# A change to a kernel

A Trainium2 kernel in raw Bass. Each change is traced through the code before it is run; then its result is given, and at the end why.

## The inputs

From the reference program:

~~~python
kernel_name = 'mk_vit_tower_postln_d1_tok_img256_r4_991035'
~~~

The reference program's inputs, by name, type and shape:

~~~text
x: float32 [16, 3, 128, 128]
L0_tok_conv_w: float32 [64, 3, 16, 16]
L0_tok_conv_b: float32 [64]
L0_tok_ln_w: float32 [64]
L0_tok_ln_b: float32 [64]
L0_tok_qkv_w: float32 [192, 64]
L0_tok_qkv_b: float32 [192]
L0_tok_proj_w: float32 [64, 64]
L0_tok_proj_b: float32 [64]
L0_tok_ff_w1: float32 [256, 64]
L0_tok_ff_b1: float32 [256]
L0_tok_ff_w2: float32 [64, 256]
L0_tok_ff_b2: float32 [64]
L0_attn_Wq: float32 [64, 64]
L0_attn_bq: float32 [64]
L0_attn_Wk: float32 [64, 64]
L0_attn_bk: float32 [64]
L0_attn_Wv: float32 [64, 64]
L0_attn_bv: float32 [64]
L0_attn_beta: float32 [2]
L0_ffn_ln1_w: float32 [64]
L0_ffn_ln2_w: float32 [64]
L0_ffn_wq: float32 [64, 64]
L0_ffn_wk: float32 [32, 64]
L0_ffn_wv: float32 [32, 64]
L0_ffn_wo: float32 [64, 64]
L0_ffn_router_w: float32 [8, 64]
L0_ffn_w1: float32 [8, 170, 64]
L0_ffn_w2: float32 [8, 64, 170]
L0_ffn_w3: float32 [8, 170, 64]
~~~

## The kernel

This version passes the check below. Parts that the changes do not touch are left out, as marked.

~~~python
import math
from contextlib import ExitStack
import concourse.bass as bass
from concourse import mybir
ALU = mybir.AluOpType
ACT = mybir.ActivationFunctionType
AX = mybir.AxisListType.X
F32 = mybir.dt.float32
F32R = mybir.dt.float32r
BF16 = mybir.dt.bfloat16
P = 128
B, C, IMG, PATCH = 16, 3, 128, 16
GRID = IMG // PATCH
N = GRID * GRID
D = 64
HALF = 64
COLS = B * N * D // P
HC = COLS // 2
KCH = C * PATCH * PATCH // P
W8 = B // 2
HEADS, HD = 8, 8
SLOTS = HEADS // 2
FF = 256
FH, FHD, FKV = 4, 16, 2
NE, HID = 8, 170
REST = HID - P
PER_REST = P // REST
RESTS = -(-NE // PER_REST)
CH = RESTS + NE
UPBUF = 3
def experts_of(chunk):
    if chunk < RESTS:
        return range(chunk * PER_REST, min((chunk + 1) * PER_REST, NE))
    return range(chunk - RESTS, chunk - RESTS + 1)
DOWN_AT = [D * n for n in range(CH + 1)]
EPS = 1e-5
EPS_RMS = 1e-6
XW = 2 * COLS + D
PAIR = 4 * HC
PACK_A = dict(ident=P, conv_b=1, centring=P, pos=N, ln_w=1, ln_b=1, ln2=1)
PACK_B = dict(ff1=FF, ff1_b=2, ff2=2 * D, ff2_b=1, wq=P, wk=P, wv=P, proj=P, bq=2, bk=1, bv=1, bp=1,
              slot_mask=SLOTS, group_mask=2)
PACK_C = dict(aqk=P, av=P, centring=P, abq=1, abk=1, abv=D, beta=2, cosines=2 * N,
              fq=P, fq_turned=P, fk=P, fk_turned=P, fv=2 * FKV * FHD, fo=P, router=NE, rope_cos=N, rope_sin=N,
              causal=2 * N, fhead_mask=FH // 2, rank=NE, ln1=1, pick=2 * NE, pick_rest=2 * RESTS * PER_REST)
PACK_D = dict(up=2 * CH * P)
PACK_E = dict(down=DOWN_AT[CH])
def width(pack):
    return sum(pack.values())
def columns(pack, name):
    at = 0
    for key, n in pack.items():
        if key == name:
            return slice(at, at + n)
        at += n
    raise KeyError(name)
def build(nc, x0, x0_last, x1, pack_a, pack_b, pack_c, pack_d, pack_e, out):
    with ExitStack() as ctx:
        def sb(name, shape, dt=F32):
            return ctx.enter_context(nc.sbuf_tensor(name, shape, dt))
        made = {}
        def sem(name):
            if name not in made:
                made[name] = ctx.enter_context(nc.semaphore(name))
            return made[name]
        idle_bf = sb("idle_bf", [P, 512], BF16)
        PS = ctx.enter_context(nc.psum_tensor("PS", [P, 8, 512], F32))
        A = sb("pack_a_sb", [P, width(PACK_A)])
# ... lines 69 to 74 left out
        def a(name):
            return A[:, columns(PACK_A, name)]
        def b(name):
            return Bp[:, columns(PACK_B, name)]
        def c(name):
            return Cp[:, columns(PACK_C, name)]
# ... lines 81 to 122 left out
        on = s2[:, :].rearrange("q (w d) -> q w d", d=D)
# ... lines 124 to 166 left out
        CONSTS = (1.0, EPS, EPS_RMS, EPS_RMS * EPS, -1.0)
        def const(value):
            n = CONSTS.index(value)
            return consts[:, n:n + 1]
        values_and_centring = Cp[:, columns(PACK_C, "av").start:columns(PACK_C, "centring").stop]
        PAIR_BANKS = (2, 6)
        QK2_BANKS = (4, 5)
        def two_products(g, k):
            return PS[:, PAIR_BANKS[g]:PAIR_BANKS[g] + 2, 0:HC].rearrange("q s (u k d) -> q u s k d", u=2, k=2)[:, :, :, k]
        def by_block(t, g):
            return half(t, g).rearrange("q (u s d) -> q u s d", u=2, s=2)
        ident_r = sb("ident_r", [P, P], F32R)
        bias_parts = sb("bias_parts", [P, 2, N], F32R)
        def tiles(t):
            return t[:, :].rearrange("q (t d) -> q t d", d=D)
        def half(t, g):
            return t[:, g * HC:(g + 1) * HC]
        def vo_part(h2, p, g):
            return vo[HALF * h2:HALF * h2 + HALF, p, 4 * g:4 * g + 4, :, h2, 0:HD]
        def vo3_part(h2, p, g):
            return vo3[HALF * h2:HALF * h2 + HALF, p, 4 * g:4 * g + 4, :, h2, 0:FHD]
        SCORE_BANKS = (6, 2)
        TURNED_BANKS = ((1, 4), (3, 7))
        UP_BANKS = ((2, 6), (1, 3), (0, 5))
        DOWN_BANKS = (4, 3, 0, 5, 4, 3, 0, 5)
        REST_SPREAD_BANKS = (0, 5, 2, 6, 1, 3)
        LOGITS_BANK = 4
        ROUTED_BANK = 7
        SPREAD_BANKS = (7, 1, 7, 1, 2, 6, 1, 6)
        FINAL_BANKS = (2, 6)
        REST_BANKS = (4, 7)
        HIGH_AFTER = 3
        PARTS_AT = 6
        ROUTE_AT = 7
        ROUTE_TURN = 2 * CH - 1
        CENTRED_BANKS = (6, 7)
        TURNED_PAIR_BANKS = (2, 6)
        TURNED2_BANKS = (0, 1)
        QKV_AT = (((0, 0), (1, 0), (4, 0)), ((1, 0), (5, HC), (5, 0)))
# ... lines 206 to 227 left out
        def _(pe):
            mm, tp = nc.tensor.matmul, nc.tensor.transpose
            ident = a("ident")
            def stay_awake(n, bank, cols=512):
                for _ in range(n):
                    mm(PS[:, bank, 0:cols], idle_bf[:, 0:P], idle_bf[:, 0:cols], start=True, stop=True)
# ... lines 234 to 252 left out
            def centre_embedding(g):
                pe.wait_ge(sem(f"emb_ready{g}"), 1)
                for u in (2 * g, 2 * g + 1):
                    t = mm(PS[:, CENTRED_BANKS[g], (u % 2) * P:(u % 2 + 1) * P], emb[:, u * P:(u + 1) * P], a("centring"),
                           start=True, stop=True)
                t.then_inc(sem("emb_centred"), 1)
            def turn_embedding(g):
                pe.wait_ge(sem("ln0_normed"), g + 1)
                for u in (2 * g, 2 * g + 1):
                    t = tp(PS[:, 4 + g, (u % 2) * P:(u % 2 + 1) * P], normed[:, u * P:(u + 1) * P], ident)
                t.then_inc(sem("emb_turned"), 1)
            def ffn_up(name, src, u_banks, g):
                pe.wait_ge(sem(name + "_in"), g + 1)
                for m in range(2):
                    for s in range(2):
                        r = slice(HALF * s, HALF * s + HALF)
                        t = mm(PS[:, u_banks[g] + s, m * HC:(m + 1) * HC], b("ff1")[r, m * P:(m + 1) * P],
                               src[r, g * HC:(g + 1) * HC], start=True, stop=True)
                t.then_inc(sem(name + "_up"), 1)
            def ffn_down(name, g, bank):
                for m in range(2):
                    pe.wait_ge(sem(name + "_gelu"), 2 * g + m + 1)
                    for s in range(2):
                        r = slice(HALF * s, HALF * s + HALF)
                        t = mm(PS[r, bank, 0:HC], b("ff2")[:, m * D:(m + 1) * D],
                               hidden[:, m, s, g * HC:(g + 1) * HC], start=(m == 0), stop=(m == 1))
                t.then_inc(sem(name + "_down"), 1)
            def values(src, w, wide, bank, g):
                for u in (2 * g, 2 * g + 1):
                    at = (u % 2) * 2 * wide
                    t = mm(PS[:, bank, at:at + 2 * wide], src[:, u * P:(u + 1) * P], w, start=True, stop=True)
                return t
            def keys1(g):
                k_bank, k_at = QKV_AT[g][1]
                pe.wait_ge(sem("f1_ready"), g + 1)
                mm(PS[:, k_bank, k_at:k_at + HC], b("wk"), half(f1, g), start=True, stop=True).then_inc(sem("k1_mm"), 1)
            def queries1(g):
                q_bank, q_at = QKV_AT[g][0]
                mm(PS[:, q_bank, q_at:q_at + HC], b("wq"), half(f1, g), start=True, stop=True).then_inc(sem("q1_mm"), 1)
            def values1(g):
                values(f1, b("wv"), D, 4 + g, g).then_inc(sem("v1_mm"), 1)
            def scores1(w):
                if w % 4 == 0:
                    pe.wait_ge(sem("q1_act"), w // 4 + 1)
                    pe.wait_ge(sem("k1_act"), w // 4 + 1)
                    pe.wait_ge(sem("k1_dve"), 3 * (w // 4 + 1))
                if w >= 2:
                    pe.wait_ge(sem("att1_shifted"), w - 1)
                for s in range(2):
                    r = slice(HALF * s, HALF * s + HALF)
                    t = mm(PS[:, SCORE_BANKS[w % 2] + s, 0:HC], q_groups[r, w ^ s].rearrange("q h n -> q (h n)"),
                           k_slots[r, w ^ s].rearrange("q h n -> q (h n)"), start=True, stop=True)
                t.then_inc(sem("att1_scores"), 1)
            def turn1(w):
                pe.wait_ge(sem("att1_shifted"), w + 1)
                if w == 1:
                    pe.wait_ge(sem("q1_act"), 2)
                if w >= 2:
                    pe.wait_ge(sem("att1_probs"), w - 1)
                for ch in range(4):
                    t = tp(PS[:, w % 2, ch * P:(ch + 1) * P], shifted[:, w % 2, ch * P:(ch + 1) * P], ident)
                t.then_inc(sem("att1_turned"), 1)
            def mix1(w):
# ... lines 316 to 319 left out
                wide = 2 * (HD + 1)
                for ch in range(4):
                    for s in range(2):
                        of, to = w ^ s, HALF * ((w ^ s) % 2)
                        at = ((w % 4 // 2 * 2 + s) * 4 + ch) * wide
                        col = (2 * s + ch % 2) * P + (ch // 2) * HALF
                        t = mm(PS[to:to + HALF, 4 + w // 4, at:at + wide], probs[:, w % 2, col:col + HALF],
                               vo[:, of % 2, (w // 2) * 2 + s, ch].rearrange("q e d -> q (e d)"), start=True, stop=True)
                t.then_inc(sem("att1_mixed"), 1)
            def mixed_to_features(name, bank, g):
                pe.wait_ge(sem(name + "_divided"), g + 1)
                for k in range(2):
                    t = tp(PS[:, bank, k * P:(k + 1) * P], s2[:, (2 * g + k) * P:(2 * g + k + 1) * P], ident)
                t.then_inc(sem(name + "_back"), 1)
            def project1(g):
                pe.wait_ge(sem("att1_ready"), g + 1)
                mm(PS[:, 2 + g, 0:HC], b("proj"), half(attended, g),
                   start=True, stop=True).then_inc(sem("proj_mm"), 1)
# ... lines 338 to 383 left out
            def open_scores2(g):
                for n in range(2):
                    mm(PS[:, g, 0:HC].rearrange("q (w n) -> q w n", n=N), ident_r[:, :],
                       bias_parts[:, n].unsqueeze(1).to_broadcast([P, 4, N]), start=(n == 0), stop=(n == 1), skip_group_check=True)
# ... lines 388 to 396 left out
            def queries_keys2(g):
                pe.wait_ge(sem("h3_ready"), g + 1)
                for s in range(2):
                    r = slice(HALF * s, HALF * s + HALF)
                    t = mm(PS[:, QK2_BANKS[s], 0:HC], c("aqk")[r], h3[r, g * HC:(g + 1) * HC], start=True, stop=True)
                t.then_inc(sem("qk2_mm"), 1)
            def turn2(g):
                pe.wait_ge(sem("att2_shifted"), g + 1)
                for u in (2 * g, 2 * g + 1):
                    t = tp(PS[:, TURNED2_BANKS[g], (u % 2) * P:(u % 2 + 1) * P], s2_shift[:, u * P:(u + 1) * P], ident)
                t.then_inc(sem("att2_turned"), 1)
            def scores2(g):
                pe.wait_ge(sem("q2_act"), g + 1)
                pe.wait_ge(sem("k2_dve"), g + 1)
                for w in range(4 * g, 4 * g + 4):
                    for s in range(2):
                        r = slice(HALF * s, HALF * s + HALF)
                        t = mm(PS[r, g, (w % 4) * N:(w % 4 + 1) * N], q2[r, w * N:(w + 1) * N],
                               k2[r, w * N:(w + 1) * N], start=False, stop=True, skip_group_check=True)
                t.then_inc(sem("att2_scores"), 1)
            def values2(g):
                for u in (2 * g, 2 * g + 1):
                    for s in range(2):
                        r = slice(HALF * s, HALF * s + HALF)
                        t = mm(PS[:, PAIR_BANKS[g] + s, (u % 2) * P:(u % 2 + 1) * P].rearrange("q (k d) -> q k d", k=2), h3[r, u * P:(u + 1) * P],
                               values_and_centring[r].rearrange("q (k s d) -> q k s d", k=2, s=2)[:, :, s],
                               start=True, stop=True)
                t.then_inc(sem("v2_mm"), 1)
            def mix2(g):
                pe.wait_ge(sem("v2_ready"), g + 1)
                pe.wait_ge(sem("att2_probs"), g + 1)
                for u in (2 * g, 2 * g + 1):
                    for s in range(2):
                        for p in range(2):
                            r = slice(HALF * p, HALF * p + HALF)
                            at = HC + (u % 2) * (D + 1)
                            t = mm(PS[r, PAIR_BANKS[g] + s, at:at + D + 1], p2[r, u, s * HALF:(s + 1) * HALF],
                                   v2[r, 2 * u + s, :], start=True, stop=True)
                t.then_inc(sem("att2_mixed"), 1)
            def open_scores3(i):
                mm(PS[:, 4 * (i // 2) + i % 2, :], ident_bf[:, :], causal_bf[:, :], start=True, stop=True, skip_group_check=True)
# ... lines 438 to 452 left out
            open_scores3(1)
            open_scores3(2)
            stay_awake(2, 5)
            open_scores3(3)
            def turn_h4(g):
                pe.wait_ge(sem("h4n_ready"), g + 1)
                for u in (2 * g, 2 * g + 1):
                    t = tp(PS[:, 3 + 4 * g, (u % 2) * P:(u % 2 + 1) * P], h4n[:, u * P:(u + 1) * P], ident)
                t.then_inc(sem("h4_turned"), 1)
            def values3(g):
                values(h4f, c("fv"), FKV * FHD, 3 + 4 * g, g).then_inc(sem("v3_mm"), 1)
            def turned_pair(g, pair):
                pe.wait_ge(sem("h4f_ready"), g + 1)
                for n, name in enumerate(pair):
                    t = mm(PS[:, TURNED_PAIR_BANKS[pair[0] == "fq"], n * HC:(n + 1) * HC], c(name), half(h4f, g), start=True, stop=True)
                t.then_inc(sem("qk3_mm"), 1)
            turn_h4(0)
            turned_pair(0, ("fk", "fk_turned"))
            turn_h4(1)
            turned_pair(0, ("fq", "fq_turned"))
            pe.wait_ge(sem("rope_k"), 1)
            turned_pair(1, ("fk", "fk_turned"))
            pe.wait_ge(sem("rope_q"), 1)
            turned_pair(1, ("fq", "fq_turned"))
            def scores3(g):
                pe.wait_ge(sem("q3_ready"), g + 1)
                pe.wait_ge(sem("k3_ready"), g + 1)
                for w in range(4 * g, 4 * g + 4):
                    for hg in range(2):
                        for s in range(2):
                            rows = slice(HALF * s + 32 * hg, HALF * s + 32 * hg + 32)
                            t = mm(PS[HALF * s:HALF * s + HALF, 4 * g + hg, (w % 4) * P:(w % 4 + 1) * P],
                                   q3[rows, w * N:(w + 1) * N], k3_heads[rows, w].rearrange("q h n -> q (h n)"),
                                   start=False, stop=True, skip_group_check=True)
                t.then_inc(sem("att3_scores"), 2)
            def turn3(i):
                if i >= 2:
                    pe.wait_ge(sem("att3_probs"), i - 1)
                pe.wait_ge(sem("att3_shifted"), i + 1)
                for n in range(4):
                    t = tp(PS[:, 2 + 4 * (i % 2), n * P:(n + 1) * P], shifted[:, i % 2, n * P:(n + 1) * P], ident)
                t.then_inc(sem("att3_turned"), 1)
            def mix3(i):
                g, ch = i // 2, i % 2
                if ch == 0:
                    pe.wait_ge(sem("v3_ready"), g + 1)
                pe.wait_ge(sem("att3_probs"), i + 1)
                wide = 2 * (FHD + 1)
                for k in range(2):
                    for s in range(2):
                        for p in range(2):
                            of, w = 2 * k + p, 4 * g + 2 * k + p
                            at = ((2 * k + s) * FKV + ch) * wide
                            t = mm(PS[HALF * p:HALF * p + HALF, 3 + 4 * g, at:at + wide],
                                   probs[:, i % 2, of * P + s * HALF:of * P + (s + 1) * HALF],
                                   vo3[:, p, (w // 2) * 2 + s, ch].rearrange("q e d -> q (e d)"), start=True, stop=True)
                t.then_inc(sem("att3_mixed"), 1)
            def open3(g):
                pe.wait_ge(sem("h4_split"), 2 * (g + 1))
                for n in range(2):
                    mm(PS[:, 4 * g, 0:HC], ident_r[:, :], xf[:, g, n], start=(n == 0), stop=(n == 1), skip_group_check=True)
            def output3(g):
                pe.wait_ge(sem("att3_ready"), g + 1)
                for u in (2 * g, 2 * g + 1):
                    t = mm(PS[:, 4 * g, (u % 2) * P:(u % 2 + 1) * P], attended3[:, u * P:(u + 1) * P], c("fo"),
                           start=False, stop=True, skip_group_check=True)
                t.then_inc(sem("fo_mm"), 1)
            def parts_to_features(g):
                pe.wait_ge(sem("parts_ready"), g + 1)
                for s in range(2):
                    for u in (2 * g, 2 * g + 1):
                        t = tp(PS[:, TURNED_BANKS[s][g], (u % 2) * P:(u % 2 + 1) * P], parts[:, 2 * u + s].rearrange("q l d -> q (l d)"), ident)
                t.then_inc(sem("parts_turned"), 1)
            scores3(0)
            values3(0)
            values3(1)
            scores3(1)
            turn3(0)
            turn3(1)
            mix3(0)
            mix3(1)
            turn3(2)
            mixed_to_features("att3", 3, 0)
            open3(0)
            output3(0)
            turn3(3)
            mix3(2)
            open3(1)
            mix3(3)
            stay_awake(2, 1)
            parts_to_features(0)
            mixed_to_features("att3", 7, 1)
            def router_products():
                pe.wait_ge(sem("router_made"), 3)
                for t8 in range(8):
                    u, s = t8 // 2, t8 % 2
                    t = mm(PS[:, LOGITS_BANK, t8 * 2 * NE:(t8 + 1) * 2 * NE], xf[:, u // 2, s, (u % 2) * P:(u % 2 + 1) * P],
                           router_parts[:, :, :].rearrange("q l e -> q (l e)"), start=True, stop=True)
                t.then_inc(sem("logits_mm"), 1)
            def routes_to_rows():
                pe.wait_ge(sem("route_split"), 1)
                for u in range(4):
                    t = tp(PS[:, ROUTED_BANK, u * P:(u + 1) * P], route_parts[:, u].rearrange("q c l k -> q (c l k)"), ident)
                t.then_inc(sem("routes_turned"), 1)
            def half_ready(g):
                pe.wait_ge(sem("xf_ready0"), g + 1)
                pe.wait_ge(sem("xf_ready1"), g + 1)
            pe.wait_ge(sem("up_split"), 2)
            half_ready(0)
            for n in range(2 * CH):
                g, ch = n // CH, n % CH
                if n == 1:
                    output3(1)
# ... lines 566 to 578 left out
                for v in range(2):
                    at = (2 * ch + v) * P
                    up = PS[:, UP_BANKS[n % UPBUF][v], :]
                    mm(up, up_hi[:, at:at + P], moving, start=True, stop=False)
                    mm(up, up_lo[:, at:at + P], moving, start=False, stop=True).then_inc(sem("up_mm"), 1)
            def expert_down(e, bank, tok):
                pe.wait_ge(sem("hh_ready"), CH + RESTS + e + 1)
                ch = RESTS + e
                for s in range(2):
                    t = mm(PS[HALF * s:HALF * s + HALF, bank, tok], down_w[:, DOWN_AT[ch]:DOWN_AT[ch] + D], hh[:, ch, s, tok],
                           start=True, stop=True)
                t.then_inc(sem("down_mm"), 1)
            def rests_down(g):
                tok = slice(g * HC, (g + 1) * HC)
                for ch in range(RESTS):
                    for s in range(2):
                        t = mm(PS[HALF * s:HALF * s + HALF, REST_BANKS[g], tok], down_w[:, DOWN_AT[ch]:DOWN_AT[ch] + D], hh[:, ch, s, tok],
                               start=(ch == 0), stop=(ch == RESTS - 1))
                t.then_inc(sem("rest_mm"), 1)
            def spread_routes(e, group):
                rows = slice(4 * NE * group, 4 * NE * (group + 1))
                mm(PS[:, SPREAD_BANKS[e], :], pick[rows, e, :], route_rows[rows, :], start=True, stop=True)\
                    .then_inc(sem("routes_spread"), 1)
            def spread_rests(t, group):
                rows = slice(4 * NE * group, 4 * NE * (group + 1))
                mm(PS[0:PER_REST * REST, REST_SPREAD_BANKS[t], :], pick_rest[rows, t, :], route_rows[rows, :], start=True, stop=True)\
                    .then_inc(sem("rests_spread"), 1)
            def turn_total(g):
                pe.wait_ge(sem("total_ready"), g + 1)
                for u in (2 * g, 2 * g + 1):
                    t = tp(PS[:, FINAL_BANKS[g], (u % 2) * P:(u % 2 + 1) * P], total[:, u * P:(u + 1) * P], ident)
                t.then_inc(sem("total_turned"), 1)
# ... lines 611 to 654 left out
        def _(act):
            f = nc.scalar.activation
            def bring_table(func):
                f(table_use[:, :], const(1.0), func)
            def roots(name, dst, factor, eps):
                for g in range(2):
                    act.wait_ge(sem(name + "_sq_sum"), g + 1)
                    f(dst[:, 4 * g:4 * g + 4], sq_sums[:, 4 * g:4 * g + 4], ACT.Sqrt, scale=factor, bias=const(eps))\
                        .then_inc(sem(name + "_std"), 1)
            def gelus(name, u_banks, g, between=None):
                act.wait_ge(sem(name + "_up"), g + 1)
                for m in range(2):
                    if m == 1 and between:
                        between()
                    f(hidden[:, m, :, g * HC:(g + 1) * HC],
                      PS[:, u_banks[g]:u_banks[g] + 2, m * HC:(m + 1) * HC],
                      ACT.Gelu_apprx_tanh, bias=b("ff1_b")[:, m:m + 1]).then_inc(sem(name + "_gelu"), 1)
            act.wait_ge(sem("set_up"), 2)
            bring_table(ACT.Sqrt)
            def squares0(g):
                act.wait_ge(sem("emb_centred"), g + 1)
                f(half(squares, g), PS[:, CENTRED_BANKS[g], 0:HC], ACT.Square).then_inc(sem("ln0_squared"), 1)
# ... lines 677 to 687 left out
            def queries1(g):
                act.wait_ge(sem("q1_mm"), g + 1)
                for h in range(2):
                    t = f(q_groups[:, 4 * g:4 * g + 4, h, :], PS[:, QKV_AT[g][0][0], 0:HC].rearrange("q (w n) -> q w n", n=N), ACT.Identity,
                          scale=b("group_mask")[:, h:h + 1], bias=b("bq")[:, h:h + 1])
                t.then_inc(sem("q1_act"), 1)
            def last_slot1(g):
                act.wait_ge(sem("kf_ready"), g + 1)
                f(k_slots[:, 4 * g:4 * g + 4, SLOTS - 1, :], half(kf, g).rearrange("q (w n) -> q w n", n=N), ACT.Copy,
                  scale=b("slot_mask")[:, SLOTS - 1:SLOTS]).then_inc(sem("k1_act"), 1)
            def values1(g):
                act.wait_ge(sem("v1_mm"), g + 1)
                src = PS[HALF:P, 4 + g, 0:HC].rearrange("q (t c e d) -> q t c e d", t=4, c=4, e=2)
                for h2_ in range(2):
                    t = f(vo_part(h2_, 1, g), src[:, :, :, h2_, :], ACT.Copy)
                t.then_inc(sem("v1_act"), 1)
# ... lines 704 to 710 left out
            def attended_copy1(g):
                act.wait_ge(sem("att1_back"), g + 1)
                f(half(attended, g), PS[:, g, 0:HC], ACT.Copy).then_inc(sem("att1_ready"), 1)
# ... lines 714 to 733 left out
            for g in range(2):
                act.wait_ge(sem("qk2_mm"), g + 1)
                for s in range(2):
                    r = slice(HALF * s, HALF * s + HALF)
                    t = f(q2[r, g * HC:(g + 1) * HC], PS[r, QK2_BANKS[s], 0:HC], ACT.Identity, scale=float(D) ** -0.5, bias=q2_bias[r, :])
                t.then_inc(sem("q2_act"), 1)
# ... lines 740 to 746 left out
            for g in range(2):
                if g == 1:
                    act.wait_ge(sem("ln1_in"), 2)
                    f(half(squares, 1), half(sum2, 1), ACT.Square).then_inc(sem("ln1_squared"), 1)
                at = slice(4 * g, 4 * g + 4)
                act.wait_ge(sem("ln1_sq_sum"), g + 1)
                f(std_rms[:, at], sq_sums[:, at], ACT.Sqrt, scale=(1.0 + EPS_RMS) / D, bias=const(EPS_RMS * EPS))\
                    .then_inc(sem("rms1_std"), 1)
            for g in range(2):
                act.wait_ge(sem("h4_turned"), g + 1)
                f(half(h4f, g), PS[:, 3 + 4 * g, 0:HC], ACT.Copy, scale=c("ln1")).then_inc(sem("h4f_ready"), 1)
            for g in range(2):
# ... lines 759 to 762 left out
                t.then_inc(sem("k3_ready"), 1)
                if g == 0:
                    bring_table(ACT.Exp)
            scale3 = float(FHD) ** -0.5
            def values3(g):
                act.wait_ge(sem("v3_mm"), g + 1)
                for h2_ in range(2):
                    for p in range(2):
                        src = PS[HALF * p:HALF * (p + 1), 3 + 4 * g, 0:P].rearrange(
                            "q (t c d) -> q t c d", t=4, c=FKV)
                        t = f(vo3_part(h2_, p, g), src, ACT.Copy)
                t.then_inc(sem("v3_ready"), 1)
            def probabilities3(i):
                act.wait_ge(sem("att3_turned"), i + 1)
                if i >= 2:
                    act.wait_ge(sem("att3_mixed"), i - 1)
                f(probs[:, i % 2, :], PS[:, 2 + 4 * (i % 2), :], ACT.Exp, scale=scale3).then_inc(sem("att3_probs"), 1)
            def attended_copy3(g):
                act.wait_ge(sem("att3_back"), g + 1)
                f(half(attended3, g), PS[:, 3 + 4 * g, 0:HC], ACT.Copy).then_inc(sem("att3_ready"), 1)
            def squares3(g):
                act.wait_ge(sem("fo_mm"), g + 1)
                f(squares_eps[:, 4 * g:4 * g + 4, 0:D], PS[:, 4 * g, 0:HC].rearrange("q (t d) -> q t d", d=D), ACT.Square,
                  scale=float(D) ** -0.5).then_inc(sem("rms2_squared"), 1)
            def high_part(g):
                act.wait_ge(sem("rms2_normed"), g + 1)
                f(parts[:, 4 * g:4 * g + 4, 0, :].bitcast(F32R), tiles(h5n)[:, 4 * g:4 * g + 4], ACT.Copy)\
                    .then_inc(sem("high_ready"), 1)
            def turned_copy(g):
                act.wait_ge(sem("parts_turned"), g + 1)
                f(xf[:, g, 1, :], PS[:, TURNED_BANKS[1][g], 0:HC], ACT.Copy).then_inc(sem("xf_ready1"), 1)
            act.wait_ge(sem("vo_set"), 6)
            values3(0)
            probabilities3(0)
            probabilities3(1)
            values3(1)
            probabilities3(2)
            attended_copy3(0)
            squares3(0)
            probabilities3(3)
            bring_table(ACT.Silu)
            turned_copy(0)
            attended_copy3(1)
            for n in range(2 * CH):
                act.wait_ge(sem("up_mm"), 2 * n + 1)
                if n >= UPBUF:
                    act.wait_ge(sem("hh_ready"), n - UPBUF + 1)
                f(gate[:, n % UPBUF, :], PS[:, UP_BANKS[n % UPBUF][0], :], ACT.Silu).then_inc(sem("gated"), 1)
                if n == 0:
                    squares3(1)
                if n == HIGH_AFTER:
                    high_part(1)
                if n == PARTS_AT - 1:
                    turned_copy(1)
                if n == ROUTE_AT + 2:
                    act.wait_ge(sem("logits_read"), 1)
                    f(small["silu_plus"][:, :, :], small["shift"][:, :, :], ACT.Silu, scale=-1.0, bias=const(1.0))\
                        .then_inc(sem("router_silu"), 1)
                if n == ROUTE_AT + 3:
                    f(small["silu_minus"][:, :, :], small["shift"][:, :, :], ACT.Silu, bias=const(-1.0))\
                        .then_inc(sem("router_silu"), 1)
                if n == ROUTE_TURN - 1:
                    act.wait_ge(sem("routes_turned"), 1)
                    f(route_rows[:, :], PS[:, ROUTED_BANK, :], ACT.Copy).then_inc(sem("route_rows_made"), 1)
            for t in (4, 5):
                used = REST * len(experts_of(t // 2))
# ... lines 829 to 847 left out
        def _(pool):
# ... lines 849 to 857 left out
            for h2_ in range(2):
                pool.wait_ge(sem("vo_set"), h2_ + 1)
                g_.memset(vo[HALF * h2_:HALF * h2_ + HALF, :, :, :, h2_, HD:HD + 1], 1.0).then_inc(sem("vo_set"), 1)
            pool.wait_ge(sem("vo_set"), 3)
            g_.memset(vo3[:, :, :, :, :, :], 0.0).then_inc(sem("vo_set"), 1)
            for h2_ in range(2):
                pool.wait_ge(sem("vo_set"), h2_ + 4)
                g_.memset(vo3[HALF * h2_:HALF * h2_ + HALF, :, :, :, h2_, FHD:FHD + 1], 1.0).then_inc(sem("vo_set"), 1)
            pool.wait_ge(sem("vo_set"), 6)
            pool.wait_ge(sem("ln0_sq_sum"), 2)
# ... lines 868 to 922 left out
            for g in range(2):
                at = slice(4 * g, 4 * g + 4)
                pool.wait_ge(sem("rms2_sq_sum"), g + 1)
                g_.tensor_tensor(rstd_rms[:, at], sq_sums[:, at], minus_half[:, at], ALU.pow).then_inc(sem("rms2_rstd"), 1)
            def pair(dst, x0, x1, op):
                return g_.tensor_tensor(small[dst][:, :, :], small[x0][:, :, :], x1, op)
            def spread(name):
                return few[name][:, :].unsqueeze(2).to_broadcast([P, 8, NE])
            routed, helped = sem("router_step"), sem("router_help")
            pool.wait_ge(routed, 1)
            pair("shift", "logits", spread("top"), ALU.subtract).then_inc(sem("logits_read"), 1)
            pool.wait_ge(routed, 3)
            pair("below1", "rank1", spread("first_rank"), ALU.subtract).then_inc(helped, 1)
# ... lines 936 to 957 left out
            def sum_pair(dst, other):
                g_.tensor_tensor(product[:, dst], product[:, dst], product[:, other], ALU.add).then_inc(sem("pairs_summed"), 1)
# ... lines 960 to 968 left out
        def _(ve):
            v = nc.vector
            def block_sums(name, w, n):
                v.reduce_sum(means[:, 0:n], w.rearrange("q (n d) -> q n d", d=D), AX).then_inc(sem("block_sums"), 1)
            def less_means(name, w, n):
                blocks = w.rearrange("q (n d) -> q n d", d=D)
                ve.wait_ge(sem("block_sums"), 1 + ("av", "abv").index(name))
                return v.scalar_tensor_tensor(out=blocks, in0=means[:, 0:n].unsqueeze(2).to_broadcast([P, n, D]),
                                              scalar=-1.0 / D, in1=blocks, op0=ALU.mult, op1=ALU.add)
            def centre(name, w, n):
                block_sums(name, w, n)
                return less_means(name, w, n)
            def sum_squares(name, g):
                ve.wait_ge(sem(name + "_squared"), g + 1)
                v.reduce_sum(sq_sums[:, 4 * g:4 * g + 4], tiles(squares)[:, 4 * g:4 * g + 4], AX)\
                    .then_inc(sem(name + "_sq_sum"), 1)
            def invert(name, g, dst, src):
                ts = slice(4 * g, 4 * g + 4)
                ve.wait_ge(sem(name + "_std"), g + 1)
                v.reciprocal(dst[:, ts], src[:, ts]).then_inc(sem(name + "_rstd"), 1)
            def scale(name, g, dst, src, by):
                ts = slice(4 * g, 4 * g + 4)
                ve.wait_ge(sem(name + "_rstd"), g + 1)
                return v.tensor_tensor(tiles(dst)[:, ts], tiles(src)[:, ts], by[:, ts].unsqueeze(2).to_broadcast([P, 4, D]),
                                       ALU.mult)
            def normalised0(g):
                ts = slice(4 * g, 4 * g + 4)
                ve.wait_ge(sem("ln0_rstd"), g + 1)
                v.tensor_tensor(tiles(normed)[:, ts], PS[:, CENTRED_BANKS[g], 0:HC].rearrange("q (t d) -> q t d", d=D),
                                rstd[:, ts].unsqueeze(2).to_broadcast([P, 4, D]), ALU.mult).then_inc(sem("ln0_normed"), 1)
            def place0(g):
                ve.wait_ge(sem("emb_turned"), g + 1)
                v.scalar_tensor_tensor(out=half(h0, g).rearrange("q (w n) -> q w n", n=N),
                                       in0=PS[:, 4 + g, 0:HC].rearrange("q (w n) -> q w n", n=N), scalar=a("ln_w"),
                                       in1=pos_b[:, :].unsqueeze(1).to_broadcast([P, W8 // 2, N]),
                                       op0=ALU.mult, op1=ALU.add).then_inc(sem("ffn1_in"), 1)
            def centre_values2():
                centre("av", c("av"), 2).then_inc(sem("v2_centred"), 1)
                ve.wait_ge(sem("v2_centred"), 1)
                centre("abv", c("abv"), 1).then_inc(sem("v2_centred"), 1)
            def keys1(g):
                ve.wait_ge(sem("k1_mm"), g + 1)
                bank, at = QKV_AT[g][1]
                if g == 1:
                    ve.wait_ge(sem("v1_mm"), 2)
                v.tensor_scalar(half(kf, g), PS[:, bank, at:at + HC], b("bk"), None, ALU.add).then_inc(sem("kf_ready"), 1)
            def first_slots1(g, slots):
                ve.wait_ge(sem("kf_ready"), g + 1)
                for h in slots:
                    t = v.tensor_scalar(k_slots[:, 4 * g:4 * g + 4, h, :], half(kf, g).rearrange("q (w n) -> q w n", n=N),
                                        b("slot_mask")[:, h:h + 1], None, ALU.mult)
                t.then_inc(sem("k1_dve"), len(slots))
            def values1(g):
                ve.wait_ge(sem("v1_mm"), g + 1)
                src = PS[0:HALF, 4 + g, 0:HC].rearrange("q (t c e d) -> q t c e d", t=4, c=4, e=2)
                for h2_ in range(2):
                    t = v.tensor_copy(vo_part(h2_, 0, g), src[:, :, :, h2_, :])
                t.then_inc(sem("v1_dve"), 1)
            def shift(name, rows, n):
                ve.wait_ge(sem(name + "_scores"), n + 1)
                if n >= 2:
                    ve.wait_ge(sem(name + "_turned"), n - 1)
                tops = top[:, n % 2, :].rearrange("q (b h) -> q b h", b=2)
                v.reduce_max(tops, rows, AX).then_inc(sem(name + "_top"), 1)
                ve.wait_ge(sem(name + "_top"), n + 1)
                v.tensor_tensor(shifted[:, n % 2, :].rearrange("q (b h n) -> q b h n", b=2, n=N), rows,
                                tops.unsqueeze(3).to_broadcast([P, 2, 4, N]), ALU.subtract)\
                    .then_inc(sem(name + "_shifted"), 1)
            def divide(name, bank, g, heads, size):
                ve.wait_ge(sem(name + "_mixed"), (4 if name == "att1" else 2) * (g + 1))
                mix = PS[:, bank, 0:4 * heads * (size + 1)].rearrange("q (w h d) -> q w h d", w=4, h=heads)
                rec = r1[:, 4 * g:4 * g + 4, 0:heads]
                v.reciprocal(rec, mix[:, :, :, size]).then_inc(sem(name + "_recip"), 1)
                ve.wait_ge(sem(name + "_recip"), g + 1)
                v.tensor_tensor(on[:, 4 * g:4 * g + 4, :].rearrange("q w (h d) -> q w h d", h=heads), mix[:, :, :, 0:size],
                                rec.unsqueeze(3).to_broadcast([P, 4, heads, size]), ALU.mult)\
                    .then_inc(sem(name + "_divided"), 1)
# ... lines 1046 to 1062 left out
            for w in range(W8):
                bank = SCORE_BANKS[w % 2]
                shift("att1", PS[:, bank:bank + 2, 0:HC].rearrange("q b (h n) -> q b h n", n=N), w)
                if w == 0:
                    ve.wait_ge(sem("vo_set"), 3)
# ... lines 1068 to 1073 left out
                if w == 6:
                    divide("att1", 4, 0, HEADS, HD)
            ve.wait_ge(sem("up_w_loaded"), 16)
            v.tensor_scalar(up_hi[:, :], up_w[:, :], a("ln2"), None, ALU.mult).then_inc(sem("up_high"), 1)
            divide("att1", 5, 1, HEADS, HD)
            ve.wait_ge(sem("biases_made"), 2)
            ve.wait_ge(sem("up_high"), 1)
            def residual1(g):
                ve.wait_ge(sem("proj_mm"), g + 1)
                v.scalar_tensor_tensor(out=half(h2, g), in0=PS[:, 2 + g, 0:HC], scalar=proj_bias[:, 0:1],
                                       in1=half(h0, g), op0=ALU.add, op1=ALU.add).then_inc(sem("ffn2_in"), 1)
            def up_low(g):
                up = slice(g * CH * P, (g + 1) * CH * P)
                v.scalar_tensor_tensor(out=up_lo[:, up], in0=up_w[:, up], scalar=a("ln2"), in1=up_hi[:, up].bitcast(F32),
                                       op0=ALU.mult, op1=ALU.subtract).then_inc(sem("up_split"), 1)
            def ffn2_out(g):
                ve.wait_ge(sem("ffn2_down"), g + 1)
                v.scalar_tensor_tensor(out=half(h3, g), in0=PS[:, 6 + g, 0:HC], scalar=b("ff2_b"),
                                       in1=half(h2, g), op0=ALU.add, op1=ALU.add).then_inc(sem("h3_ready"), 1)
            def keys2(g):
                ve.wait_ge(sem("qk2_mm"), g + 1)
                for s in range(2):
                    r, other = slice(HALF * s, HALF * s + HALF), slice(HALF - HALF * s, P - HALF * s)
                    t = v.tensor_scalar(k2[r, g * HC:(g + 1) * HC], PS[other, QK2_BANKS[s], 0:HC], c("abk")[other], None, ALU.add)
                t.then_inc(sem("k2_dve"), 1)
# ... lines 1099 to 1105 left out
            def shift2(g):
                ts = slice(4 * g, 4 * g + 4)
                rows = PS[:, g, 0:HC].rearrange("q (w n) -> q w n", n=N)
                ve.wait_ge(sem("att2_scores"), g + 1)
                v.reduce_max(s2_top[:, ts], rows, AX).then_inc(sem("att2_top"), 1)
                ve.wait_ge(sem("att2_top"), g + 1)
                v.tensor_tensor(tiles(s2_shift)[:, ts], rows, s2_top[:, ts].unsqueeze(2).to_broadcast([P, 4, N]),
                                ALU.subtract).then_inc(sem("att2_shifted"), 1)
            def values2(g):
                ve.wait_ge(sem("v2_mm"), g + 1)
                v.tensor_tensor(v2[:, 4 * g:4 * g + 4, 0:D].rearrange("q (u s) d -> q u s d", s=2), two_products(g, 0),
                                c("abv").unsqueeze(1).unsqueeze(1).to_broadcast([P, 2, 2, D]), ALU.add).then_inc(sem("v2_ready"), 1)
# ... lines 1118 to 1123 left out
            def divide2(g):
                ts = slice(4 * g, 4 * g + 4)
                mixed2 = PS[:, PAIR_BANKS[g]:PAIR_BANKS[g] + 2, HC:HC + 2 * (D + 1)].rearrange("q s (u d) -> q u s d", d=D + 1)
                r = r2[:, ts].rearrange("q (u s) -> q u s", s=2)
                ve.wait_ge(sem("att2_mixed"), g + 1)
                v.reciprocal(r, mixed2[:, :, :, D]).then_inc(sem("att2_recip"), 1)
                ve.wait_ge(sem("att2_recip"), g + 1)
                v.tensor_tensor(by_block(o2, g), mixed2[:, :, :, 0:D], r.unsqueeze(3).to_broadcast([P, 2, 2, D]),
                                ALU.mult).then_inc(sem("o2_ready"), 1)
            def residual2(g):
                ve.wait_ge(sem("o2_ready"), g + 1)
                v.tensor_tensor(by_block(sum2, g), two_products(g, 1), by_block(o2, g), ALU.add).then_inc(sem("ln1_in"), 1)
            def normalised1(g):
                invert("rms1", g, rstd_rms, std_rms)
                scale("rms1", g, h4n, sum2, rstd_rms).then_inc(sem("h4n_ready"), 1)
            divide2(0)
            values2(1)
            residual2(0)
            ve.wait_ge(sem("ln1_in"), 1)
            v.tensor_tensor(half(squares, 0), half(sum2, 0), half(sum2, 0), ALU.mult).then_inc(sem("ln1_squared"), 1)
            sum_squares("ln1", 0)
            divide2(1)
            residual2(1)
            normalised1(0)
            sum_squares("ln1", 1)
            normalised1(1)
            cos_sin = Cp[:, columns(PACK_C, "rope_cos").start:columns(PACK_C, "rope_sin").stop].rearrange(
                "q (k n) -> q k n", k=2).unsqueeze(2).to_broadcast([P, 2, 4, N])
            def rotate(g, pair):
                ve.wait_ge(sem("qk3_mm"), 2 * g + pair + 1)
                return v.tensor_tensor(rope[:, 2 * pair:2 * pair + 2, g * HC:(g + 1) * HC].rearrange("q k (w n) -> q k w n", n=N),
                                       PS[:, TURNED_PAIR_BANKS[pair], :].rearrange("q (k w n) -> q k w n", k=2, n=N),
                                       cos_sin, ALU.mult)
            for g in range(2):
                rotate(g, 0).then_inc(sem("rope_k"), 1)
                ve.wait_ge(sem("rope_k"), g + 1)
                v.tensor_tensor(half(kr, g), half(rope[:, 0], g), half(rope[:, 1], g), ALU.add).then_inc(sem("kr_ready"), 1)
                rotate(g, 1).then_inc(sem("rope_q"), 1)
            def shift3(i):
                g, hg = i // 2, i % 2
                shift("att3", PS[:, 4 * g + hg, :].rearrange("q (b h n) -> q b h n", b=2, n=N), i)
            def normalised(g):
                ts = slice(4 * g, 4 * g + 4)
                ve.wait_ge(sem("rms2_rstd"), g + 1)
                v.tensor_tensor(tiles(h5n)[:, ts], PS[:, 4 * g, 0:HC].rearrange("q (t d) -> q t d", d=D),
                                rstd_rms[:, ts].unsqueeze(2).to_broadcast([P, 4, D]), ALU.mult).then_inc(sem("rms2_normed"), 1)
            def low_part(g):
                ts = slice(4 * g, 4 * g + 4)
                ve.wait_ge(sem("high_ready"), g + 1)
                v.tensor_tensor(parts[:, ts, 1, :], tiles(h5n)[:, ts], parts[:, ts, 0, :], ALU.subtract)\
                    .then_inc(sem("parts_ready"), 1)
            def turned_copy(g):
                ve.wait_ge(sem("parts_turned"), g + 1)
                v.tensor_copy(xf[:, g, 0, :], PS[:, TURNED_BANKS[0][g], 0:HC]).then_inc(sem("xf_ready0"), 1)
            def residual(g):
                v.tensor_tensor(half(h45, g), PS[:, 4 * g, 0:HC], half(h4, g), ALU.add).then_inc(sem("h45_ready"), 1)
            def sum_squares3(g):
                ve.wait_ge(sem("rms2_squared"), g + 1)
                v.reduce_sum(sq_sums[:, 4 * g:4 * g + 4], squares_eps[:, 4 * g:4 * g + 4], AX).then_inc(sem("rms2_sq_sum"), 1)
            def high_part(g):
                ts = slice(4 * g, 4 * g + 4)
                ve.wait_ge(sem("rms2_rstd"), g + 1)
                v.tensor_tensor(parts[:, ts, 0, :].bitcast(F32R), PS[:, 4 * g, 0:HC].rearrange("q (t d) -> q t d", d=D),
                                rstd_rms[:, ts].unsqueeze(2).to_broadcast([P, 4, D]), ALU.mult).then_inc(sem("high_ready"), 1)
            shift3(0)
            shift3(1)
            shift3(2)
            scale("ln1", 0, h4, sum2, rstd).then_inc(sem("h4_ready"), 1)
            scale("ln1", 1, h4, sum2, rstd).then_inc(sem("h4_ready"), 1)
            divide("att3", 3, 0, FH, FHD)
            shift3(3)
            sum_squares3(0)
            high_part(0)
            normalised(0)
            ve.wait_ge(sem("rms2_normed"), 1)
            low_part(0)
            divide("att3", 7, 1, FH, FHD)
            turned_copy(0)
            residual(0)
            def spread(name):
                return few[name][:, :].unsqueeze(2).to_broadcast([P, 8, NE])
            rank = c("rank").unsqueeze(1).to_broadcast([P, 8, NE])
            logit_parts = PS[:, LOGITS_BANK, 0:16 * NE].rearrange("q (t l e) -> q t e l", l=2, e=NE)
            routes = route_parts[:, :, 2, :]
            routed = sem("router_step")
            helped = sem("router_help")
            def top_of(dst, src):
                return v.reduce_max(few[dst][:, :], small[src][:, :, :], AX)
            def sum_of(dst, src):
                return v.reduce_sum(few[dst][:, :], small[src][:, :, :], AX)
            for n in range(2 * CH):
                g, ch = n // CH, n % CH
                ve.wait_ge(sem("gated"), n + 1)
                ve.wait_ge(sem("up_mm"), 2 * n + 2)
                v.tensor_tensor(hh[:, ch, :, g * HC:(g + 1) * HC], PS[:, UP_BANKS[n % UPBUF][1], :].rearrange("q (s c) -> q s c", s=2),
                                gate[:, n % UPBUF, :].rearrange("q (s c) -> q s c", s=2), ALU.mult).then_inc(sem("hh_ready"), 1)
                if n == 0:
# ... lines 1221 to 1226 left out
                if n == PARTS_AT - 2:
                    turned_copy(1)
                if n == ROUTE_AT:
                    ve.wait_ge(sem("logits_mm"), 1)
# ... lines 1231 to 1234 left out
                if n == ROUTE_AT + 2:
                    ve.wait_ge(sem("logits_read"), 1)
                    v.scalar_tensor_tensor(out=small["rank1"][:, :, :], in0=small["shift"][:, :, :], scalar=0.0, in1=rank,
                                           op0=ALU.is_equal, op1=ALU.mult).then_inc(routed, 1)
                if n == ROUTE_AT + 3:
# ... lines 1240 to 1280 left out
            def weight_rest(t):
                used = REST * len(experts_of(t // 2))
                ve.wait_ge(sem("rests_spread"), t + 3)
                v.tensor_tensor(hh[0:used, t // 2, t % 2, :], PS[0:used, REST_SPREAD_BANKS[t], :], hh[0:used, t // 2, t % 2, :], ALU.mult)\
                    .then_inc(sem("rest_weighted"), 1)
# ... lines 1286 to 1297 left out
            def total_of(g):
                ve.wait_ge(sem("experts_summed"), 2)
                ve.wait_ge(sem("pairs_summed"), 4)
                v.tensor_tensor(half(summed, g), half(summed, g), half(product[:, 4], g), ALU.add).then_inc(sem("experts_summed"), 1)
                ve.wait_ge(sem("experts_summed"), g + 3)
                ve.wait_ge(sem("rest_mm"), g + 1)
                v.tensor_tensor(half(total, g), half(PS[:, REST_BANKS[g], :], g), half(summed, g), ALU.add)\
                    .then_inc(sem("total_ready"), 1)
            def residual_of(g):
                ve.wait_ge(sem("total_turned"), g + 1)
                ve.wait_ge(sem("h45_step"), g + 3)
                v.tensor_tensor(half(h6, g), PS[:, FINAL_BANKS[g], 0:HC], half(h45, g), ALU.add).then_inc(sem("h6_ready"), 1)
# ... lines 1310 to 1321 left out
def layouts(np, t):
    def w(name):
        return np.asarray(t[name])
    def both(m):
        return np.concatenate([m, m], axis=0)
    def diag(m):
        n = m.shape[1]
        z = np.zeros((P, 2 * n), np.float32)
        z[:D, :n] = m
        z[D:, n:] = m
        return z
    def col(vec):
        return both(vec.reshape(D, 1))
    def row(vec):
        return np.broadcast_to(vec.reshape(1, -1), (P, vec.size))
    def pack(names, parts):
        assert {k: v.shape[1] for k, v in parts.items()} == names, \
            {k: v.shape for k, v in parts.items() if v.shape[1] != names.get(k)}
        return np.ascontiguousarray(np.concatenate([parts[k] for k in names], axis=1))
# ... lines 1341 to 1363 left out
    cosines = np.concatenate([np.cos(two_pi * dist / np.float32(period)) for period in (24.0, 720.0)], axis=1)
    inv_freq = 1.0 / 10000.0 ** (np.arange(0, FHD, 2, dtype=np.float32) / FHD)
    freqs = np.outer(n, inv_freq)
    emb = np.concatenate([freqs, freqs], axis=-1)
    cos, sin = np.cos(emb).T.astype(np.float32), np.sin(emb).T.astype(np.float32)
    sign = np.where(np.arange(FHD) < FHD // 2, -1.0, 1.0)[:, None].astype(np.float32)
    turned = (np.arange(FHD) + FHD // 2) % FHD
    wq = w("L0_ffn_wq").reshape(FH, FHD, D)
    wk = w("L0_ffn_wk").reshape(FKV, FHD, D)[[h // (FH // FKV) for h in range(FH)]]
    spread_row, rest_col = np.arange(P)[:, None], np.arange(2 * RESTS * PER_REST)[None, :]
    causal = np.where(n[:, None] >= n[None, :], 0.0, -1e30).astype(np.float32)
    pack_c = pack(PACK_C, dict(
# ... lines 1376 to 1383 left out
        rope_cos=both(np.tile(cos, (FH, 1))), rope_sin=both(np.tile(sign * sin, (FH, 1))),
        causal=both(np.tile(causal, (1, 2))),
        fhead_mask=(feature // FHD % (FH // 2) == np.arange(FH // 2)[None, :]).astype(np.float32),
        rank=row(np.arange(NE, 0, -1).astype(np.float32)), ln1=col(w("L0_ffn_ln1_w")),
        pick=((spread_row % NE == np.arange(2 * NE)[None, :] // 2) & (spread_row // NE % 2 == np.arange(2 * NE)[None, :] % 2)).astype(np.float32),
# ... lines 1389 to 1393 left out
    for ch in range(CH):
# ... lines 1395 to 1402 left out
    at = KCH // 2 - 1
    last = np.concatenate([x[0, at].reshape(P, 2, 2 * HC), weights[at].reshape(P, 2, D)], axis=2).transpose(1, 0, 2)
    return dict(x0=np.ascontiguousarray(np.concatenate([x[0, :at], weights[:at]], axis=2)), x0_last=np.ascontiguousarray(last), x1=np.ascontiguousarray(x[1]), pack_a=pack_a, pack_b=pack_b, pack_c=pack_c, pack_d=pack_d, pack_e=down)
def kernel(**inputs):
# ... lines 1407 to 1411 left out
    for name, arr in layouts(np, inputs).items():
        arrays[name + "_dram"] = arr
        args.append(nc.dram_tensor(name + "_dram", arr.shape, mybir.dt.from_np(arr.dtype), kind="ExternalInput").ap())
    args.append(nc.dram_tensor("out_dram", (B, N, D), F32, kind="ExternalOutput").ap())
# ... lines 1416 to 1419 left out
~~~

## The check

Each version is built for the chip and then run in the instruction-level simulator with its race detector on. The run must end, and the outputs must be finite and agree with the reference within bounds. A version can fail by a data race, a semaphore race, a deadlock, NaN or inf, wrong values, a read of memory that it has not written, or a refusal by the build. The simulator fills memory that was never written with NaN and refuses most reads of bytes that still belong to an earlier tile.

## Change 1, to the kernel above

~~~diff
--- before.py
+++ after.py
@@ -474,17 +474,19 @@
             turned_pair(1, ("fk", "fk_turned"))
             pe.wait_ge(sem("rope_q"), 1)
             turned_pair(1, ("fq", "fq_turned"))
-            def scores3(g):
+            def scores3(i):
+                g, k = i // 2, i % 2
                 pe.wait_ge(sem("q3_ready"), g + 1)
                 pe.wait_ge(sem("k3_ready"), g + 1)
-                for w in range(4 * g, 4 * g + 4):
+                for w in (4 * g + 2 * k, 4 * g + 2 * k + 1):
                     for hg in range(2):
                         for s in range(2):
                             rows = slice(HALF * s + 32 * hg, HALF * s + 32 * hg + 32)
-                            t = mm(PS[HALF * s:HALF * s + HALF, 4 * g + hg, (w % 4) * P:(w % 4 + 1) * P],
+                            at = hg * HC + (w % 2) * P
+                            t = mm(PS[HALF * s:HALF * s + HALF, 4 * g + k, at:at + P],
                                    q3[rows, w * N:(w + 1) * N], k3_heads[rows, w].rearrange("q h n -> q (h n)"),
                                    start=False, stop=True, skip_group_check=True)
-                t.then_inc(sem("att3_scores"), 2)
+                t.then_inc(sem("att3_scores"), 1)
             def turn3(i):
                 if i >= 2:
                     pe.wait_ge(sem("att3_probs"), i - 1)
@@ -493,15 +495,15 @@
                     t = tp(PS[:, 2 + 4 * (i % 2), n * P:(n + 1) * P], shifted[:, i % 2, n * P:(n + 1) * P], ident)
                 t.then_inc(sem("att3_turned"), 1)
             def mix3(i):
-                g, ch = i // 2, i % 2
-                if ch == 0:
+                g, k = i // 2, i % 2
+                if k == 0:
                     pe.wait_ge(sem("v3_ready"), g + 1)
                 pe.wait_ge(sem("att3_probs"), i + 1)
                 wide = 2 * (FHD + 1)
-                for k in range(2):
+                for ch in range(2):
                     for s in range(2):
                         for p in range(2):
-                            of, w = 2 * k + p, 4 * g + 2 * k + p
+                            of, w = 2 * ch + p, 4 * g + 2 * k + p
                             at = ((2 * k + s) * FKV + ch) * wide
                             t = mm(PS[HALF * p:HALF * p + HALF, 3 + 4 * g, at:at + wide],
                                    probs[:, i % 2, of * P + s * HALF:of * P + (s + 1) * HALF],
@@ -524,11 +526,13 @@
                         t = tp(PS[:, TURNED_BANKS[s][g], (u % 2) * P:(u % 2 + 1) * P], parts[:, 2 * u + s].rearrange("q l d -> q (l d)"), ident)
                 t.then_inc(sem("parts_turned"), 1)
             scores3(0)
+            scores3(1)
             values3(0)
+            scores3(2)
+            turn3(0)
+            scores3(3)
+            turn3(1)
             values3(1)
-            scores3(1)
-            turn3(0)
-            turn3(1)
             mix3(0)
             mix3(1)
             turn3(2)
@@ -800,8 +804,8 @@
             attended_copy3(0)
             squares3(0)
             probabilities3(3)
+            turned_copy(0)
             bring_table(ACT.Silu)
-            turned_copy(0)
             attended_copy3(1)
             for n in range(2 * CH):
                 act.wait_ge(sem("up_mm"), 2 * n + 1)
@@ -1160,8 +1164,8 @@
                 v.tensor_tensor(half(kr, g), half(rope[:, 0], g), half(rope[:, 1], g), ALU.add).then_inc(sem("kr_ready"), 1)
                 rotate(g, 1).then_inc(sem("rope_q"), 1)
             def shift3(i):
-                g, hg = i // 2, i % 2
-                shift("att3", PS[:, 4 * g + hg, :].rearrange("q (b h n) -> q b h n", b=2, n=N), i)
+                g, k = i // 2, i % 2
+                shift("att3", PS[:, 4 * g + k, :].rearrange("q (b h n) -> q b h n", b=2, n=N), i)
             def normalised(g):
                 ts = slice(4 * g, 4 * g + 4)
                 ve.wait_ge(sem("rms2_rstd"), g + 1)
@@ -1189,8 +1193,8 @@
             shift3(1)
             shift3(2)
             scale("ln1", 0, h4, sum2, rstd).then_inc(sem("h4_ready"), 1)
+            divide("att3", 3, 0, FH, FHD)
             scale("ln1", 1, h4, sum2, rstd).then_inc(sem("h4_ready"), 1)
-            divide("att3", 3, 0, FH, FHD)
             shift3(3)
             sum_squares3(0)
             high_part(0)
~~~

### Trace

Step 1, the hunks in order.
- `scores3(g)` becomes `scores3(i)`. The bank goes from `4 * g + hg` to `4 * g + k`, the column from `(w % 4) * P` to `hg * HC + (w % 2) * P`, and the `att3_scores` increment from 2 to 1.
- `mix3(i)`: `i % 2` now selects window pair `k`, `ch` becomes the loop, and `of` becomes `2 * ch + p`.
- PE order: scores3(0), scores3(1), values3(0), scores3(2), turn3(0), scores3(3), turn3(1), values3(1).
- ACT: `turned_copy(0)` moves before `bring_table(ACT.Silu)`.
- `shift3`: `hg` is renamed `k`; the bank expression has the same values.
- DVE: `divide("att3", 3, 0, ...)` moves before the second `scale("ln1", 1, ...)`.

Step 2, sizes. COLS = 16*64*64/128 = 512, HC = 256, P = 128. Call i=0 has g=0, k=0, w in {0, 1}, bank 0, with columns 0, 128 for hg=0 and 256, 384 for hg=1. Each output is 128 wide, so all 512 columns are covered once. Call i=1 has w in {2, 3}, bank 1. Call i=2 has w in {4, 5}, bank 4. Call i=3 has w in {6, 7}, bank 5. `open_scores3(i)` writes bank `4 * (i // 2) + i % 2`, the same four banks, over all 512 columns, with the mask repeating every 64 columns. Values under `start=False` therefore land on a valid seed. `stay_awake(2, 5)` stands before `open_scores3(3)`, so bank 5 keeps its seed.

Step 3, does the new block order reach the mix correctly? `shift` splits a bank into 8 blocks of 64 and keeps their order. `turn3` transposes four 128-column blocks, where block `n` is now 2*hg + w%2. `mix3` reads `of = 2 * ch + p` with w = 4g+2k+p. For i=0, ch=1, p=1: of=3, the block written at 256+128 by hg=1, w=1. For i=3, ch=0, p=1: of=1, w=7, stored at 128. The value operand is `vo3[:, p, (w // 2) * 2 + s, ch]`; for w=7 that is slot 6+s. The destination `((2 * k + s) * FKV + ch) * wide` covers the same 8 places of 34 columns, up to 272, now split between two calls by k. The values agree.

Step 4, semaphore counts. `att3_scores` was 2, 4 and is now 1, 2, 3, 4. `shift3(i)` waits for i+1, met by exactly scores3(i). `divide("att3", 3, 0)` waits for `att3_mixed` 2, meaning mix3(0) and mix3(1), which complete windows 0 to 3 for both kv groups. The second divide waits for 4. The counts close.

Step 5, could the new PE order block? scores3(2) needs `q3_ready` 2 and `k3_ready` 2; their producers feed from `qk3_mm`, whose four products were issued earlier. On ACT the `k3_ready` loop precedes `values3(0)`, and part of that loop is left out. turn3(0) needs shift 0, which needs scores 1. turn3(1) needs shift 1, and shift3(2) needs `att3_turned` 1 and `att3_scores` 3, both already issued. ACT runs values3(0), probabilities 0 and 1, then values3(1), in line with PE's turns followed by values3(1). mix3(0) needs `v3_ready` 1 and `att3_probs` 1. No cycle appears.

Step 6, bank reuse across engines. turn3(0) writes bank 2 and turn3(1) bank 6, where `rotate` read. The wait on `att3_shifted` 1 follows all rotates on the strict FIFO Vector queue, and scores3(2), with its q3/k3 waits, also stands in front. values3(1) writes bank 7, whose turned h4 was read before `h4f_ready` 2, which `turned_pair(1, ...)` awaits. open3(0) on bank 0 follows turn3(2), hence shift 2, and open3(1) on bank 4 follows turn3(3). These stay ordered.

Step 7, the moved ACT and DVE lines. `turned_copy(0)` waits for `parts_turned` 1, which comes from PE after mix3(3); that needs probabilities3(3), issued before it on ACT. A Copy is in every table set. `divide` writes r1 and s2 while `scale` writes h4, so they share no destination. The divide needs nothing from the second `h4_ready`: PE reaches mix3(1) before open3(0), whose `h4_split` wait is the first that depends on it.

Step 8, do two matmuls with different row tiles write one bank × quadrant with nothing between them? The operands use `rows = slice(HALF * s + 32 * hg, ...+ 32)`, so the row tile is 0, 64, 32, 96 for (hg,s) = (0,0), (0,1), (1,0), (1,1). Before, for g=0, hg=0 wrote bank 0 and hg=1 bank 1. In bank 0, partitions 0-63 were written from row tile 0 only, and 64-127 from row tile 64 only.
Now for i=0, w=0:
- hg=0, s=0: rows 0-31, bank 0, partitions 0-63, columns 0-127.
- hg=0, s=1: rows 64-95, bank 0, partitions 64-127, columns 0-127.
- hg=1, s=0: rows 32-63, bank 0, partitions 0-63, columns 256-383.
- hg=1, s=1: rows 96-127, bank 0, partitions 64-127, columns 256-383.
The first and third have different row tiles and the same bank and quadrants 0 and 1; the second and fourth likewise in quadrants 2 and 3. Disjoint columns do not help, as the conflict is by bank × quadrant.

Step 9, does anything order them? No `wait_ge` stands inside the `w`, `hg`, `s` loops; the only increment is after the last product. In-order start and finish does not close this: the Trainium skill's TensorE page says matmuls in different row tiles run concurrently, starting about 4 ns apart. Its "PSUM — Partial Sum Buffer" page says different row tiles may not access the same bank at the same time, that software must synchronise them, and that two such writes into one bank × quadrant raised the collision error at 4 or more fp32 columns. Here each writes 128 columns. The same pattern recurs at w=1 and in banks 1, 4 and 5.

Step 10, is this pattern avoided elsewhere? `scores1` sends s to `SCORE_BANKS[w % 2] + s`, `ffn_up` to `u_banks[g] + s`, `queries_keys2` to `QK2_BANKS[s]`, `values2` to `PAIR_BANKS[g] + s`. `scores2` shares a bank, but its two row halves write different partition halves. So every printed row-tiled product of this kind keeps row tiles apart, and only the new `scores3` mixes them.

Step 11, weighing. Arithmetic, counts, buffer reuse and progress all close. The fault that remains is the unordered pair of row tiles in bank 0 in scores3(0), met at the first window. The forecast is a PSUM bank conflict, reported as a data race. The residual doubt is whether the simulator models conflicts between two TensorE writes; if it does not, the version gives right values and passes.

Verdict before the run: it fails with a data race (chance of passing: 30 in 100).

### Result

The version failed with a data race.

~~~text
PsumBankConflict: PSUM bank conflict (core 0): PE WRITE(PS) and the earlier PE WRITE(PS) both use PSUM bank 0, partitions 0-31, and nothing orders them: the earlier instruction is PE instruction #274 and engine PE is only synchronized with PE instructions through #269. PSUM collision: two Tensor Engine matmuls from different row tiles (stationary operands at SBUF partitions 0 and 32, tiling mode 32x64) write the same PSUM bank quadrant (partitions 0-63 and 0-63) without ordering. The PE array runs different row tiles of one tiling mode concurrently; on trn2 this is NRT error 1004 (PSUM_COLLISION) at 4 or more fp32 columns per matmul and silently wrong sums at 1-2 columns.
Prior Instruction I-444 :  PE Matmult wait:S[k3_ready]>=1 out=[dt.float32@PS_set:[[4096, 64], [1, 128]]] in=[dt.float32@shared_x_set:[[6528, 32], [1, 128]], dt.float32@qf_set:[[512, 32], [1, 64]]] start_tensor_calc=False stop_tensor_calc=True tile_size=(32, 64) tile_position=(0, 0) 
Current Instruction I-446 :  PE Matmult out=[dt.float32@PS_set+256:[[4096, 64], [1, 128]]] in=[dt.float32@shared_x_set+208896:[[6528, 32], [1, 128]], dt.float32@qf_set+16384:[[512, 32], [1, 64]]] start_tensor_calc=False stop_tensor_calc=True tile_size=(32, 64) tile_position=(32, 0) 
~~~

## Trying a fix

Steps 8 and 9 found this fault. I-444 is w=0, hg=0, s=0, at SBUF partition 0. I-446 is hg=1, s=0, at partition 32. Both write bank 0, partitions 0-63, and PE is synchronised only through #269 while the earlier product is #274.

~~~diff
--- before.py
+++ after.py
@@ -479,6 +479,9 @@
                 pe.wait_ge(sem("q3_ready"), g + 1)
                 pe.wait_ge(sem("k3_ready"), g + 1)
-                for w in (4 * g + 2 * k, 4 * g + 2 * k + 1):
-                    for hg in range(2):
+                for hg in range(2):
+                    if hg == 1:
+                        t.then_inc(sem("att3_half_scores"), 1)
+                        pe.wait_ge(sem("att3_half_scores"), i + 1)
+                    for w in (4 * g + 2 * k, 4 * g + 2 * k + 1):
                         for s in range(2):
                             rows = slice(HALF * s + 32 * hg, HALF * s + 32 * hg + 32)
~~~

Both windows of hg=0 finish before hg=1 starts, so each bank changes row tile once, behind a completion wait. Within one hg, s=0 and s=1 write different partition halves. The new semaphore counts 1 to 4, and each later increment is issued after the earlier wait. One more semaphore is needed. The larger doubt is scores3(3), now after turn3(0): a left-out alias between its operands and a buffer written early could show a second race. Chance of passing: 84 in 100.

The patched version passed the check.

The pass confirms that one completion wait between the `hg` halves of each `scores3(i)` cures the fault; the patched version was not run on a chip. It keeps the split by window pair and gives up the overlap of the hg=0 and hg=1 products within a call. The try says that each bank changes row tile once, which holds for each bank and quadrant: within a bank, s=0 and s=1 still alternate between two row tiles, in different partition halves. The doubt about an alias with the operands of scores3(3) did not show in this run. Another place to mend would be the bank choice, with `hg` in the bank, but `shift3` would then have to read two banks.

## Why change 1 failed

The deciding rule comes from the skill's PSUM page: matmuls of different row tiles of one tiling mode must not write one bank and quadrant unordered, and disjoint columns do not help.

The kernel before the change was protected by bank `4 * g + hg`, which gave each `hg` a bank of its own.

A chip would be harmed: error 1004 was measured at 4 or more fp32 columns, and each product here writes 128. This version on a chip: not run.

The trace in hindsight. The forecast was right. Steps 8 and 9 decided it, and both hold. The result settles step 11's doubt whether the checker models conflicts between two TensorE writes: it does. Step 2 assumes that `causal_bf` repeats every 64 columns over its 512, but its making is left out. Step 5 leans on a `k3_ready` loop that is partly left out. Step 7 says that the `h4_split` wait of `open3(0)` is the first to depend on the second `h4_ready`, but the lines that raise `h4_split` are left out, and that wait asks only for 2 where `open3(1)` asks for 4. Step 7 also says that the divide and the scale share no destination, but the lines that place r1, s2 and h4 are left out, so their names alone do not show it. Step 10 speaks of every printed row-tiled product but passes over `spread_routes` and `spread_rests`, whose row group is an argument and whose calls are left out. The verdict rests on none of these. The patched version passed with the banks and columns of the change kept, so the missing order was the fault, not the layout by itself.

To carry over. When a change regroups row-tiled matmuls so that a loop index moves from the bank to the column, list row tile, bank and output quadrants for each product. Two different row tiles of one tiling mode in one bank and quadrant need ordering, whatever their columns.
